# Windowed attention, feed-forward, gated recurrence and feed-forward on eight sequences

A Trainium2 kernel in raw Bass, and a series of changes to it. Each change is traced through the code, then its result is given.

The activations of all eight sequences stay in `x` while the kernel runs a batch loop for windowed attention, a feed-forward pass, a loop over `NT` chunks for the recurrence, and a second feed-forward pass. The sync engine loads constants, weights and activations on `ld_c`, `ld_x` and `ld_w`, shifts `V` into `Vs` in each batch, and stores the result. The tensor engine does transposes and matmuls into eight PSUM banks, the scalar engine does table functions and many of the copies out of PSUM, and the vector engine does statistics, reductions and residual adds. Each engine runs its own stream, and semaphores with running counts, such as `A["xn"]` or `C["bs"]`, order every hand-over. `ini` and `cst` count the memsets, casts and `dconv` products that set buffers up.

## The inputs

The reference program's inputs, by name, type and shape:

~~~text
L0_attn_a_x: float32 [8, 512, 256]
L0_attn_a_Wq: float32 [256, 256]
L0_attn_a_Wkv: float32 [256, 256]
L0_attn_a_Wo: float32 [256, 256]
L0_attn_a_bo: float32 [256]
L0_attn_a_Wo0: float32 [256, 256]
L0_attn_a_bo0: float32 [256]
L0_attn_b_Wr: float32 [256, 256]
L0_attn_b_Wk: float32 [256, 256]
L0_attn_b_Wv: float32 [256, 256]
L0_attn_b_Wg: float32 [256, 256]
L0_attn_b_Wt: float32 [256, 256]
L0_attn_b_Wa: float32 [256, 256]
L0_attn_b_Wb: float32 [256, 256]
L0_attn_b_Wo: float32 [256, 256]
L0_attn_b_conv_w: float32 [256, 1, 4]
L0_attn_b_base_decay: float32 [256]
L0_attn_b_ln_weight: float32 [256]
L0_ffn_w_up: float32 [1024, 256]
L0_ffn_w_down: float32 [256, 1024]
~~~

## The kernel

This version passes the check below. Parts that the changes do not touch are left out, as marked.

~~~python
from contextlib import ExitStack
import numpy as np
import concourse.bass as bass
from concourse import mybir
F32 = mybir.dt.float32
F16 = mybir.dt.float16
BF16 = mybir.dt.bfloat16
ALU = mybir.AluOpType
ACT = mybir.ActivationFunctionType
AXX = mybir.AxisListType.X
B, L, D = 8, 512, 256
P = 128
H, HD = 16, 16
NT = L // P
KD = D // P
SEG = L // 8
FF = 1024
NF = FF // P
LANES = 16
WCH = D * FF // LANES // B
HI_X, HI_H = 2.0 ** 11, 2.0 ** 7
LN_EPS = 1e-5
STEPS = 8
RENORM = 4
CH = P
NB = CH // STEPS
QW, QKK, QKKA, QK, QV = range(5)
def row(ap, n=HD):
    return ap.unsqueeze(1).to_broadcast([P, HD, n])
def col(ap, n=HD):
    return ap.unsqueeze(2).to_broadcast([P, n, HD])
def ij(ap):
    return ap.rearrange("p (i j) -> p i j", j=HD)
def build(nc, a_in, out):
    with ExitStack() as ctx:
        def sem(name):
            return ctx.enter_context(nc.semaphore(name))
        def sb(name, shape, dt=F32, where=ctx):
            return where.enter_context(nc.sbuf_tensor(name, shape, dt))
# ... lines 40 to 48 left out
        dconv = sb("dconv", [P, 4, KD, P])
        decay = sb("decay", [P, HD])
        wup = sb("wup", [P, KD, FF], F16)
        wdn = sb("wdn", [P, NF, D], F16)
        ident = sb("ident", [P, P])
        identh = sb("identh", [P, P], F16)
        identb = sb("identb", [P, P], BF16)
        mask = sb("mask", [P, 2, P], BF16)
        ones = sb("ones", [P, P])
        pad = sb("pad", [P, 1])
        bank = [ctx.enter_context(nc.psum_tensor(f"bank{i}", [P, 512], F32)) for i in range(8)]
        early = ExitStack()
        wraw = sb("wraw", [P, 2, KD * FF], F32, early)
        wneg = sb("wneg", [P, KD * FF], F16, early)
        lane = sb("lane", [2 * LANES, WCH], F32, early)
        carry = sb("carry", [2 * LANES, 1], F32, early)
        lsum = sb("lsum", [P, 2, LANES], F32, early)
        thr = sb("thr", [P, 2, 2], F32, early)
        st = sb("st", [P, NT, 6], F32, early)
        mv = sb("mv", [P, NT, 2], F32, early)
        vv = sb("vv", [P, 2, NT], F32, early)
        sd = sb("sd", [P, 2, NT], F32, early)
        rstd = sb("rstd", [P, NT], F32, early)
        den = sb("den", [P, NT], F32, early)
        xn = sb("xn", [P, NT, D], F32, early)
        mid = ExitStack()
        mask_f = sb("mask_f", [P, 2, P], F32, mid)
        xnT = sb("xnT", [P, KD, L], F32, mid)
        zc = sb("zc", [P, 2 * H, HD], F32, mid)
        zs = sb("zs", [P, 2 * H, HD], F32, mid)
        zr = sb("zr", [P, 2, H, HD], F32, mid)
        qk4 = sb("qk4", [P, 2, H, 4, HD], F16, mid)
        qT = sb("qT", [P, H // 2, L], F16, mid)
        kT = sb("kT", [P, H // 2, SEG + L], F16, mid)
        V = sb("V", [P, NT, H, HD + 1], F32, mid)
        Vs = sb("Vs", [P, NT, H, HD + 1], F32, mid)
        nmax = sb("nmax", [P, 2, 4], F32, mid)
        prob = sb("prob", [P, 2, 4, P], F32, mid)
        probT = sb("probT", [P, 2, 4, P], F32, mid)
        rden = sb("rden", [P, H], F32, mid)
        o_a = sb("o_a", [P, H, HD], F32, mid)
        oT_a = sb("oT_a", [P, KD, P], F32, mid)
        mid.close()
        xh = sb("xh", [P, 2, KD, L], F16, mid)
        h = sb("h", [P, 2, L], F32, mid)
        hh = sb("hh", [P, 2, 2, L], F16, mid)
        hsq = sb("hsq", [P, 2, L], F32, mid)
        ssq = sb("ssq", [P, 2, L], F32, mid)
        ysc = sb("ysc", [P, 3, NT], F32, mid)
        mid.close()
        early.close()
        late = ctx
# ... lines 101 to 107 left out
        R = sb("R", [P, CH + STEPS, 5, HD], F32, late)
        recept = sb("recept", [P, CH, HD], F32, late)
        stg = sb("stg", [P, STEPS, 5, HD], F32, late)
        U = sb("U", [P, STEPS, HD * HD], F32, late)
# ... lines 112 to 127 left out
        otmp = sb("otmp", [P, 2, D], F32, late)
        ld_w, ld_c, ld_x, cst, ini = sem("ld_w"), sem("ld_c"), sem("ld_x"), sem("cst"), sem("ini")
        w_ld, w_abs, w_scan, w_car, w_lan, w_cp, w_tree, w_thr, w_neg, w_q = (
            sem("w_" + n) for n in "ld abs scan car lan cp tree thr neg q".split())
        A = {n: sem("a_" + n) for n in (
            "bs ag ve sd rs xn xt xc pj rp zr v vs hiq lo qt qc kc s mx ex pt pc pv rd on ot oc op x1 x2").split()}
        Fs = [{n: sem(f"f{i}_" + n) for n in (
            "bs ag ve sd dn rs sc xn xt hi lo up g hh hl sq ss sm sr s1 s2 dnm x").split()} for i in range(2)]
        C = {n: sem("c_" + n) for n in (
            "bs ag ve sd rs y yt yc hal cv x1 x2 pj ev tr rc gt fn w1 w2 w3 w4 ka rg").split()}
        S = {n: sem("s_" + n) for n in (
            "u x sq pn rt sg kap z d k wu lam rsum rse stg wl pl sl sgc nl rl sl2 z0").split()}
        O = {n: sem("o_" + n) for n in "rc m1 m2 tr go gt gc pr sq sd dn rs t x".split()}
        st_out = sem("st_out")
        def ffn_pe(pe, i):
# ... lines 143 to 146 left out
            with pe.Fori(0, B) as b:
# ... lines 148 to 178 left out
                for u in range(NT):
                    last = pe.matmul(bank[0][:, u:u + 1], ssq[:, (NF - 1) % 2, u * P:(u + 1) * P], ones[:, 0:1],
                                     start=True, stop=True, skip_group_check=True)
                last.then_inc(f["sm"], 1)
        def ffn_act(act, i):
            f = Fs[i]
            with act.Fori(0, B) as b:
                act.wait_ge(f["ve"], b * 2 + 2)
                act.activation(sd[:, :, :], vv[:, :, :], ACT.Sqrt).then_inc(f["sd"], 1)
                for k in range(KD):
                    act.wait_ge(f["xt"], b * KD + k + 1)
                    act.wait_ge(f["up"], b * NF)
                    act.activation(xh[:, 0, k, :], bank[k][:, :], ACT.Copy).then_inc(f["hi"], 1)
                for n in range(NF):
                    act.wait_ge(f["up"], b * NF + n + 1)
                    if n >= 2:
                        act.wait_ge(f["hl"], b * NF + n - 1)
                    else:
                        act.wait_ge(f["hl"], b * NF)
                    act.activation(h[:, n % 2, :], bank[2 + n % 2][:, :], ACT.Gelu, scale=1.0 / HI_X).then_inc(f["g"], 1)
                    act.wait_ge(f["g"], b * NF + n + 1)
                    if n >= 2:
                        act.wait_ge(f["dnm"], b * NF + n - 1)
                        act.wait_ge(f["ss"], b * NF + n - 1)
                    else:
                        act.wait_ge(f["dnm"], b * NF)
                        act.wait_ge(f["ss"], b * NF)
                    act.activation(hh[:, n % 2, 0, :], h[:, n % 2, :], ACT.Copy, scale=HI_H).then_inc(f["hh"], 1)
                    act.activation(hsq[:, n % 2, :], h[:, n % 2, :], ACT.Square).then_inc(f["sq"], 1)
                act.wait_ge(f["sm"], b + 1)
                act.activation(ysc[:, 0, :], bank[0][:, 0:NT], ACT.Sqrt, scale=1.0 / FF).then_inc(f["sr"], 1)
        def ffn_dve(dve, i):
            f = Fs[i]
            with dve.Fori(0, B) as b:
                n0 = dve.snap(b * NT)
                for u in range(NT):
                    dve.bn_stats(st[:, u, :], x[:, bass.ds(n0 + u, 1), :].squeeze(1)).then_inc(f["bs"], 1)
                dve.wait_ge(f["bs"], b * NT + NT)
                dve.memset(pad[:, :], 0.0)
                for u in range(NT):
                    dve.bn_aggr(mv[:, u, :], st[:, u, :]).then_inc(f["ag"], 1)
                dve.wait_ge(f["ag"], b * NT + NT)
                dve.tensor_scalar(vv[:, 0, :], mv[:, :, 1], LN_EPS, None, ALU.add).then_inc(f["ve"], 1)
                dve.tensor_copy(vv[:, 1, :], mv[:, :, 1]).then_inc(f["ve"], 1)
                dve.wait_ge(f["sd"], b + 1)
                dve.scalar_tensor_tensor(den[:, :], sd[:, 0, :], 1e-8, sd[:, 1, :], ALU.mult, ALU.add).then_inc(f["dn"], 1)
                dve.wait_ge(f["dn"], b + 1)
                dve.reciprocal(rstd[:, :], den[:, :]).then_inc(f["rs"], 1)
                dve.wait_ge(f["rs"], b + 1)
                dve.tensor_scalar(rstd[:, :], rstd[:, :], HI_X, None, ALU.mult).then_inc(f["sc"], 1)
                dve.wait_ge(f["sc"], b + 1)
                dve.wait_ge(f["xt"], b * KD)
                for u in range(NT):
                    dve.tensor_scalar(xn[:, u, :], x[:, bass.ds(n0 + u, 1), :].squeeze(1), mv[:, u, 0:1],
                                      rstd[:, u:u + 1], ALU.subtract, ALU.mult).then_inc(f["xn"], 1)
                for k in range(KD):
                    dve.wait_ge(f["hi"], b * KD + k + 1)
                    dve.tensor_tensor(xh[:, 1, k, :], bank[k][:, :], xh[:, 0, k, :], ALU.subtract).then_inc(f["lo"], 1)
                for n in range(NF):
                    dve.wait_ge(f["hh"], b * NF + n + 1)
                    dve.scalar_tensor_tensor(hh[:, n % 2, 1, :], h[:, n % 2, :], HI_H, hh[:, n % 2, 0, :],
                                             ALU.mult, ALU.subtract).then_inc(f["hl"], 1)
                    dve.wait_ge(f["sq"], b * NF + n + 1)
                    if n == 0:
                        dve.wait_ge(f["sm"], b)
                        dve.tensor_copy(ssq[:, 0, :], hsq[:, 0, :]).then_inc(f["ss"], 1)
                    else:
                        dve.wait_ge(f["ss"], b * NF + n)
                        dve.tensor_tensor(ssq[:, n % 2, :], ssq[:, (n - 1) % 2, :], hsq[:, n % 2, :],
                                          ALU.add).then_inc(f["ss"], 1)
                dve.wait_ge(f["sr"], b + 1)
                dve.tensor_scalar(ysc[:, 1, :], ysc[:, 0, :], 1e-8, HI_H, ALU.add, ALU.mult).then_inc(f["s1"], 1)
                dve.wait_ge(f["s1"], b + 1)
                dve.reciprocal(ysc[:, 2, :], ysc[:, 1, :]).then_inc(f["s2"], 1)
                dve.wait_ge(f["s2"], b + 1)
                dve.wait_ge(f["dnm"], b * NF + NF)
                for u in range(NT):
                    xt = x[:, bass.ds(n0 + u, 1), :].squeeze(1)
                    dve.scalar_tensor_tensor(xt, bank[4 + u][:, 0:D], ysc[:, 2, u:u + 1], xt,
                                             ALU.mult, ALU.add).then_inc(f["x"], 1)
        block = ctx.enter_context(nc.Block())
        @block.sync
        def _(sp):
            sp.dma_start(ident[:, :], a_in["c_ident"]).then_inc(ld_c, 16)
            sp.dma_start(mask_f[:, :, :], a_in["c_mask"]).then_inc(ld_c, 16)
            sp.dma_start(rope[:, :, :, :, :], a_in["c_rope"]).then_inc(ld_c, 16)
            sp.dma_start(x[:, :, :], a_in["x"].rearrange("b (u p) d -> p (b u) d", p=P)).then_inc(ld_x, 16)
            sp.dma_start(wqkv[:, :, :], a_in["wqkv"].rearrange("(k p) n -> p k n", p=P)).then_inc(ld_c, 16)
            sp.dma_start(wo_a[:, :, :, :], a_in["wo_a"].rearrange("w (k p) n -> p w k n", p=P)).then_inc(ld_c, 16)
            for half, b0 in ((slice(0, SEG), "bo0"), (slice(SEG, P), "bo")):
                sp.dma_start(bias_a[half, 0, :], a_in[b0].partition_broadcast(P - SEG)).then_inc(ld_c, 16)
            sp.dma_start(bias_a[:, 1, :], a_in["bo"].partition_broadcast(P)).then_inc(ld_c, 16)
            sp.dma_start(wraw[:, 0, :], a_in["w_up"].rearrange("(k p) n -> p k n", p=P)).then_inc(ld_w, 16)
            sp.dma_start(wraw[:, 1, :], a_in["w_down"].rearrange("(k p) n -> p k n", p=P)).then_inc(ld_w, 16)
            sp.dma_start(wcat[:, :, :], a_in["wcat"].rearrange("(k p) n -> p k n", p=P)).then_inc(ld_w, 16)
            sp.dma_start(wo_b[:, :, :], a_in["wo_b"].rearrange("(k p) n -> p k n", p=P)).then_inc(ld_w, 16)
            sp.dma_start(conv[:, :, :], a_in["conv_w"].rearrange("(k p) n -> p k n", p=P)).then_inc(ld_w, 16)
            sp.dma_start(ln_w[:, :], a_in["ln_weight"].partition_broadcast(P)).then_inc(ld_w, 16)
            for b in range(B):
                sp.dma_start(decay[b * H:(b + 1) * H, :],
                             a_in["base_decay"].rearrange("(h i) -> h i", i=HD)).then_inc(ld_w, 16)
            with sp.Fori(0, B) as b:
                sp.wait_ge(w_car, b + 1)
                sp.dma_start(lane[:, :], a_in["lanes"].rearrange("l (c n) -> l c n", n=WCH)[:, bass.ds(b, 1), :].squeeze(1)
                             ).then_inc(w_ld, 16)
                sp.wait_ge(A["v"], b * NT + NT)
                sp.dma_start(Vs[0:SEG, 1:NT, :, :], V[SEG:P, 0:NT - 1, :, :]).then_inc(A["vs"], 16)
                sp.dma_start(Vs[SEG:P, :, :, :], V[0:SEG, :, :, :]).then_inc(A["vs"], 16)
            ov = out.rearrange("b (u p) d -> p b u d", p=P)
            xv = x[:, :, :].rearrange("p (b u) d -> p b u d", u=NT)
            with sp.Fori(0, B) as b:
                sp.wait_ge(Fs[1]["x"], b * NT + NT)
                sp.dma_start(ov[:, bass.ds(b, 1), :, :], xv[:, bass.ds(b, 1), :, :]).then_inc(st_out, 16)
            sp.wait_ge(st_out, 16 * B)
        NLC, NLW = 16 * 8, 16 * (6 + B)
        @block.tensor
        def _(pe):
            pe.wait_ge(ld_c, NLC)
            pe.wait_ge(ini, 6)
            with pe.Fori(0, B) as b:
                for k in range(KD):
                    if k == 0:
                        pe.wait_ge(A["x1"], b * NT)
                        pe.wait_ge(A["oc"], b * NT)
                    pe.wait_ge(A["xn"], b * NT + NT)
                    for u in range(NT):
                        last = pe.transpose(bank[k][:, u * P:(u + 1) * P], xn[:, u, k * P:(k + 1) * P], ident[:, :])
                    last.then_inc(A["xt"], 1)
                pe.wait_ge(A["xc"], b * KD + KD)
                pe.wait_ge(A["on"], b * NT)
                for u in range(NT + 1):
# ... lines 310 to 316 left out
                    if u >= 1:
# ... lines 318 to 320 left out
                        for w in range(2):
# ... lines 322 to 328 left out
                            for hp in range(H // 2):
                                last = pe.transpose(dst[:, hp, :],
                                                    qk4[:, w, 2 * hp:2 * hp + 2, :, :].rearrange("p a c d -> p (a c d)"),
                                                    identh[:, :])
                            last.then_inc(A["qt"], 1)
                pe.wait_ge(A["qc"], b * NT + NT)
# ... lines 335 to 338 left out
                def heads(v):
                    return [2 * (4 * (v // 2) + i) + v % 2 for i in range(4)]
                for w in range(n_units + 2):
                    if w < n_units:
                        u, v = divmod(w, 4)
                        par = v % 2
                        if w >= 2:
                            pe.wait_ge(A["ex"], b * 16 + w - 1)
                        else:
                            pe.wait_ge(A["ex"], b * 16)
                        sc = bank[6 + w % 2]
                        pe.matmul(sc[:, :].rearrange("p (i t) -> p i t", t=P), identb[:, :],
                                  mask[:, min(u, 1), :].unsqueeze(1).to_broadcast([P, 4, P]),
                                  start=True, stop=False, skip_group_check=True)
                        for i, hd in enumerate(heads(v)):
                            for s in range(2):
                                q0 = u * P + s * SEG
                                last = pe.matmul(sc[s * SEG:(s + 1) * SEG, i * P:(i + 1) * P],
                                          qT[par * 64:par * 64 + 64, hd // 2, q0:q0 + SEG],
                                          kT[par * 64:par * 64 + 64, hd // 2, q0:q0 + P],
                                          start=False, stop=(i == 3), skip_group_check=True)
                        last.then_inc(A["s"], 1)
                    if 1 <= w <= n_units:
                        t = w - 1
                        pe.wait_ge(A["ex"], b * 16 + t + 1)
                        if t >= 2:
                            pe.wait_ge(A["pc"], b * 16 + t - 1)
                        for i in range(4):
                            last = pe.transpose(bank[4 + t % 2][:, i * P:(i + 1) * P], prob[:, t % 2, i, :], ident[:, :])
                        last.then_inc(A["pt"], 1)
                    if w >= 2:
# ... lines 370 to 374 left out
                        for i, hd in enumerate(heads(v)):
                            for s, val in enumerate((Vs, V)):
                                last = pe.matmul(bank[2 + u % 2][s * SEG:(s + 1) * SEG, hd * 17:hd * 17 + 17],
                                                 probT[:, t % 2, i, s * SEG:(s + 1) * SEG], val[:, u, hd, :],
                                                 start=True, stop=True, skip_group_check=True)
                        last.then_inc(A["pv"], 1)
                        if v == 3:
                            pe.wait_ge(A["on"], b * NT + u + 1)
                            pe.wait_ge(A["oc"], b * NT + u)
                            for k in range(KD):
                                last = pe.transpose(bank[0][:, k * P:(k + 1) * P],
                                                    o_a[:, k * 8:(k + 1) * 8, :].rearrange("p h d -> p (h d)"), ident[:, :])
                            last.then_inc(A["ot"], 1)
                            pe.wait_ge(A["oc"], b * NT + u + 1)
                            pe.wait_ge(A["x1"], b * NT + u)
                            parts = ((0, SEG, 0), (SEG, P, 1)) if u == 0 else ((0, P, 1),)
                            for p0, p1, which in parts:
                                for k in range(KD):
                                    last = pe.matmul(bank[1][p0:p1, 0:D], oT_a[:, k, p0:p1], wo_a[:, which, k, :],
                                                     start=(k == 0), stop=(k == KD - 1), skip_group_check=True)
                            last.then_inc(A["op"], 1)
            pe.wait_ge(w_car, B + 1)
            pe.wait_ge(A["mx"], B * 16)
            pe.wait_ge(A["ex"], B * 16)
            pe.transpose(bank[7][:, 0:2 * LANES], carry[:, 0:1].to_broadcast([2 * LANES, P]),
                         ident[0:2 * LANES, 0:2 * LANES]).then_inc(w_lan, 1)
            ffn_pe(pe, 0)
            with pe.Fori(0, NT) as c:
                for b in range(B):
# ... lines 404 to 406 left out
                    for k in range(KD):
                        last = pe.transpose(bank[b % 2][:, k * P:(k + 1) * P], y[:, b % 2, k * P:(k + 1) * P], ident[:, :])
                    last.then_inc(C["yt"], 1)
                    pe.wait_ge(C["yc"], c * B + b + 1)
                    if b >= 2:
                        pe.wait_ge(C["x2"], c * B + b - 1)
                    for k in range(KD):
                        for tap in range(4):
                            last = pe.matmul(bank[2 + b % 2][:, k * P:(k + 1) * P], yT[:, k, b, tap:tap + P],
                                             dconv[:, tap, k, :], start=(tap == 0), stop=(tap == 3),
                                             skip_group_check=True)
                    last.then_inc(C["cv"], 1)
                pe.wait_ge(C["x2"], c * B + B)
# ... lines 420 to 443 left out
                pe.wait_ge(S["z0"], c + 1)
                pe.matmul(bank[0][:, 0:P], ident[:, :], U[:, STEPS - 1, 0:P], start=True, stop=True).then_inc(S["rsum"], 1)
                with pe.Fori(0, NB) as m:
                    for g in range(2):
# ... lines 448 to 458 left out
                for g in range(4):
                    for e in range(4):
                        last = pe.transpose(bank[4 + g][:, e * P:(e + 1) * P], ov[:, :, 4 * g + e], ident[:, :])
                    last.then_inc(O["tr"], 1)
                for b in range(B):
# ... lines 464 to 467 left out
                    for k in range(KD):
                        last = pe.transpose(bank[b % 2][:, k * P:(k + 1) * P], go[:, b, k * P:(k + 1) * P], ident[:, :])
                    last.then_inc(O["gt"], 1)
                    pe.wait_ge(O["gc"], c * B + b + 1)
# ... lines 472 to 481 left out
        def _(act):
            with act.Fori(0, B) as b:
# ... lines 484 to 487 left out
                for k in range(KD):
                    act.wait_ge(A["xt"], b * KD + k + 1)
                    act.activation(xnT[:, k, :], bank[k][:, :], ACT.Copy).then_inc(A["xc"], 1)
                act.wait_ge(A["pv"], b * 16)
                act.wait_ge(A["s"], b * 16)
                for u in range(NT):
# ... lines 494 to 496 left out
                    act.activation(V[:, u, :, 0:HD], zr[:, 1, :, :], ACT.Copy).then_inc(A["v"], 1)
                    act.activation(qk4[:, 0, :, 0:4:2, :], zr[:, 0, :, :].unsqueeze(2).to_broadcast([P, H, 2, HD]),
                                   ACT.Copy).then_inc(A["hiq"], 1)
                    act.activation(qk4[:, 1, :, 0:2, :], zr[:, 1, :, :].unsqueeze(2).to_broadcast([P, H, 2, HD]),
                                   ACT.Copy).then_inc(A["hiq"], 1)
                    act.wait_ge(A["qt"], b * 2 * NT + 2 * u + 1)
# ... lines 503 to 514 left out
                    if w >= 5 and (w - 5) % 4 == 0:
                        u = (w - 5) // 4
                        act.wait_ge(A["ot"], b * NT + u + 1)
                        act.wait_ge(A["op"], b * NT + u)
                        act.activation(oT_a[:, :, :], bank[0][:, 0:D].rearrange("p (k t) -> p k t", t=P),
                                       ACT.Copy).then_inc(A["oc"], 1)
            ffn_act(act, 0)
            act.wait_ge(ld_w, NLW)
            act.activation(decay[:, :], decay[:, :], ACT.Exp, scale=-1.0).then_inc(C["fn"], 1)
            act.wait_ge(ini, 9)
            with act.Fori(0, NT) as c:
                act.wait_ge(C["ve"], c + 1)
                act.activation(ve_b[:, 1, :], ve_b[:, 0, :], ACT.Sqrt).then_inc(C["sd"], 1)
                for b in range(B):
                    act.wait_ge(C["yt"], c * B + b + 1)
                    act.wait_ge(C["hal"], c + 1)
                    act.activation(yT[:, :, b, 3:3 + P], bank[b % 2][:, 0:D].rearrange("p (k t) -> p k t", t=P),
                                   ACT.Copy).then_inc(C["yc"], 1)
                for q in range(8):
# ... lines 534 to 595 left out
        @block.vector
        def _(dve):
            dve.memset(ones[:, :], 1.0).then_inc(cst, 1)
            dve.memset(V[:, :, :, :], 1.0).then_inc(ini, 1)
            dve.memset(Vs[:, :, :, :], 0.0).then_inc(ini, 1)
            dve.memset(kT[:, :, 0:SEG], 0.0).then_inc(ini, 1)
            dve.memset(carry[:, :], 0.0).then_inc(w_car, 1)
            dve.wait_ge(ld_w, NLW)
            dve.wait_ge(ld_c, NLC)
            for half, full in ((identh[:, :], ident[:, :]), (identb[:, :], ident[:, :]), (mask[:, :, :], mask_f[:, :, :])):
                dve.tensor_copy(half, full).then_inc(ini, 1)
            for tap in range(4):
                for k in range(KD):
                    dve.tensor_scalar(dconv[:, tap, k, :], ident[:, :], conv[:, k, tap:tap + 1], 0.1,
                                      ALU.mult, ALU.mult).then_inc(cst, 1)
            dve.wait_ge(ld_x, 16)
            dve.wait_ge(ini, 6)
            with dve.Fori(0, B) as b:
                n0 = dve.snap(b * NT)
                dve.wait_ge(w_abs, b + 1)
                dve.wait_ge(w_car, b + 1)
                dve.tensor_tensor_scan(lane[:, :], lane[:, :], lane[:, :], carry[:, 0:1], ALU.add,
                                       ALU.max).then_inc(w_scan, 1)
                dve.wait_ge(w_scan, b + 1)
                dve.tensor_copy(carry[:, :], lane[:, WCH - 1:WCH]).then_inc(w_car, 1)
                for u in range(NT):
                    dve.bn_stats(st[:, u, :], x[:, bass.ds(n0 + u, 1), :].squeeze(1)).then_inc(A["bs"], 1)
                dve.wait_ge(A["bs"], b * NT + NT)
                dve.memset(pad[:, :], 0.0)
                for u in range(NT):
                    dve.bn_aggr(mv[:, u, :], st[:, u, :]).then_inc(A["ag"], 1)
                dve.wait_ge(A["ag"], b * NT + NT)
                dve.tensor_scalar(vv[:, 0, :], mv[:, :, 1], LN_EPS, None, ALU.add).then_inc(A["ve"], 1)
                dve.wait_ge(A["sd"], b + 1)
                dve.reciprocal(rstd[:, :], sd[:, 0, :]).then_inc(A["rs"], 1)
                dve.wait_ge(A["rs"], b + 1)
                for u in range(NT):
                    dve.tensor_scalar(xn[:, u, :], x[:, bass.ds(n0 + u, 1), :].squeeze(1), mv[:, u, 0:1],
                                      rstd[:, u:u + 1], ALU.subtract, ALU.mult).then_inc(A["xn"], 1)
                dve.wait_ge(A["s"], b * 16)
                for u in range(NT):
# ... lines 637 to 655 left out
                    for w, (hi, lo) in enumerate(((slice(0, 4, 2), slice(1, 4, 2)), (slice(0, 2), slice(2, 4)))):
                        dve.wait_ge(A["hiq"], b * 2 * NT + 2 * u + w + 1)
                        if w == 0:
                            dve.wait_ge(A["zr"], b * NT + u + 1)
                        dve.tensor_tensor(qk4[:, w, :, lo, :], zr[:, w, :, :].unsqueeze(2).to_broadcast([P, H, 2, HD]),
                                          qk4[:, w, :, hi, :], ALU.subtract).then_inc(A["lo"], 1)
                    dve.wait_ge(A["qt"], b * 2 * NT + 2 * u + 2)
                    dve.tensor_copy(kT[:, :, SEG + u * P:SEG + (u + 1) * P],
                                    bank[5][:, :].bitcast(F16).rearrange("p (h t) -> p h t", t=P)).then_inc(A["kc"], 1)
                for w in range(NT * 4 + 4):
                    if w < NT * 4:
# ... lines 667 to 669 left out
                        dve.tensor_reduce(nmax[:, w % 2, :], bank[6 + w % 2][:, :].rearrange("p (i t) -> p i t", t=P),
                                          AXX, ALU.max, negate=True).then_inc(A["mx"], 1)
                    if 1 <= w <= NT * 4:
                        t = w - 1
                        dve.wait_ge(A["pt"], b * 16 + t + 1)
                        if t >= 2:
                            dve.wait_ge(A["pv"], b * 16 + t - 1)
                        dve.tensor_copy(probT[:, t % 2, :, :],
                                        bank[4 + t % 2][:, :].rearrange("p (i t) -> p i t", t=P)).then_inc(A["pc"], 1)
                    if w >= 5 and (w - 5) % 4 == 0 or w == NT * 4 + 1:
                        u = (w - 5) // 4
                        dve.wait_ge(A["pv"], b * 16 + 4 * u + 4)
                        o17 = bank[2 + u % 2][:, 0:H * 17].rearrange("p (h d) -> p h d", d=17)
                        dve.reciprocal(rden[:, :], o17[:, :, HD]).then_inc(A["rd"], 1)
# ... lines 684 to 690 left out
                        dve.wait_ge(A["x1"], b * NT + u + 1)
                        dve.tensor_tensor(xt, xt, bias_a[:, min(u, 1), :], ALU.add).then_inc(A["x2"], 1)
            dve.wait_ge(w_lan, 1)
            dve.tensor_copy(lsum[:, :, :], bank[7][:, 0:2 * LANES].rearrange("p (w l) -> p w l", l=LANES)).then_inc(w_cp, 1)
            dve.wait_ge(w_cp, 1)
            for n, half in enumerate((8, 4, 2, 1)):
                if n:
                    dve.wait_ge(w_tree, n)
                dve.tensor_tensor(lsum[:, :, 0:half], lsum[:, :, 0:half], lsum[:, :, half:2 * half],
                                  ALU.add).then_inc(w_tree, 1)
            dve.wait_ge(w_tree, 4)
# ... lines 702 to 710 left out
                                         wneg[:, :], ALU.is_gt, ALU.subtract).then_inc(w_q, 1)
            dve.wait_ge(A["x2"], B * NT)
            ffn_dve(dve, 0)
            dve.memset(U[:, STEPS - 1, :], 0.0).then_inc(ini, 1)
            dve.memset(sg[:, :, :], 1.0 / LN_EPS).then_inc(ini, 1)
            dve.memset(lam[:, :], 1.0).then_inc(ini, 1)
            dve.memset(R[:, CH:, :, :], 0.0).then_inc(cst, 1)
            dve.memset(yT[:, :, :, P:P + 3], 0.0).then_inc(cst, 1)
            dve.wait_ge(cst, 11)
            dve.wait_ge(ini, 9)
            with dve.Fori(0, NT) as c:
                xb = x[:, :, :].rearrange("p (b u) d -> p b u d", u=NT)[:, :, bass.ds(c, 1), :].squeeze(2)
                dve.wait_ge(C["x2"], c * B)
                dve.tensor_copy(yT[:, :, :, 0:3], yT[:, :, :, P:P + 3]).then_inc(C["hal"], 1)
                for b in range(B):
                    dve.bn_stats(st_b[:, b, :], xb[:, b, :]).then_inc(C["bs"], 1)
                dve.wait_ge(C["bs"], c * B + B)
                dve.memset(pad[:, :], 0.0)
                for b in range(B):
                    dve.bn_aggr(mv_b[:, b, :], st_b[:, b, :]).then_inc(C["ag"], 1)
                dve.wait_ge(C["ag"], c * B + B)
                dve.tensor_scalar(ve_b[:, 0, :], mv_b[:, :, 1], LN_EPS, None, ALU.add).then_inc(C["ve"], 1)
                dve.wait_ge(C["sd"], c + 1)
                dve.reciprocal(ve_b[:, 2, :], ve_b[:, 1, :]).then_inc(C["rs"], 1)
                dve.wait_ge(C["rs"], c + 1)
                for b in range(B + 1):
                    if b < B:
# ... lines 738 to 760 left out
                dve.wait_ge(C["fn"], 1)
                dve.tensor_tensor(wv, wv, decay[:, :].unsqueeze(1).to_broadcast([P, CH, HD]), ALU.mult).then_inc(C["w3"], 1)
                dve.wait_ge(C["w3"], c + 1)
                dve.tensor_scalar(wv, wv, 0.01, 0.99, ALU.max, ALU.min).then_inc(C["w4"], 1)
                dve.tensor_copy(sgl, lam[:, :]).then_inc(S["z0"], 1)
                with dve.Fori(0, NB) as m:
# ... lines 767 to 846 left out
                    dve.wait_ge(O["rs"], c * B + b + 1)
                    dve.wait_ge(O["x"], c * B + b)
                    dve.scalar_tensor_tensor(otmp[:, b % 2, :], bank[2 + b % 2][:, 0:D], oss[:, 2, b:b + 1], ln_w[:, :],
                                             ALU.mult, ALU.mult).then_inc(O["t"], 1)
                    dve.wait_ge(O["t"], c * B + b + 1)
                    dve.tensor_tensor(xb[:, b, :], xb[:, b, :], otmp[:, b % 2, :], ALU.add).then_inc(O["x"], 1)
            dve.wait_ge(O["x"], NT * B)
            ffn_dve(dve, 1)
def constants():
    eye = np.eye(P, dtype=np.float32)
    m = np.zeros((P, 2, P), np.float32)
    q = np.arange(P)[:, None] % SEG
    k = np.arange(P)[None, :]
    m[:, 1, :] = np.where((k >= SEG) & (k - SEG > q), -(2.0 ** 120), 0.0)
    m[:, 0, :] = m[:, 1, :]
    m[0:SEG, 0, 0:SEG] = -(2.0 ** 120)
    inv = (1.0 / np.float32(10000.0) ** (np.arange(0, HD, 2, dtype=np.float32) / np.float32(HD))).astype(np.float32)
    ang = np.arange(L, dtype=np.float32)[:, None] * inv[None, :]
    cos = np.cos(ang.astype(np.float64))
    sin = np.sin(ang.astype(np.float64))
    t = np.zeros((L, 2, 2, HD))
    for w, scale in enumerate((HD ** -0.5, 1.0)):
        t[:, 0, w, :] = np.concatenate([cos, cos], -1) * scale
        t[:, 1, w, :] = np.concatenate([-sin, sin], -1) * scale
    t = t.reshape(NT, P, 2, 2, HD).transpose(1, 0, 2, 3, 4)
    return {"c_ident": eye, "c_mask": m, "c_rope": np.ascontiguousarray(t.astype(np.float32))}
def layout(inputs):
    g = {k: np.asarray(v) for k, v in inputs.items()}
    a, b, f = "L0_attn_a_", "L0_attn_b_", "L0_ffn_"
    cat = np.concatenate([g[b + n].T for n in ("Wr", "Wk", "Wv", "Wt", "Wa", "Wb", "Wg")], axis=1)
    return {
        "x": g[a + "x"], "wqkv": np.concatenate([g[a + "Wq"], g[a + "Wkv"]], axis=1),
        "wo_a": np.stack([g[a + "Wo0"], g[a + "Wo"]]), "bo": g[a + "bo"], "bo0": g[a + "bo0"],
        "wcat": cat, "wo_b": g[b + "Wo"].T, "conv_w": g[b + "conv_w"].reshape(D, 4),
        "base_decay": g[b + "base_decay"], "ln_weight": g[b + "ln_weight"],
        "lanes": np.concatenate([g[f + n].reshape(-1, LANES).T for n in ("w_up", "w_down")]),
        "w_up": g[f + "w_up"].T, "w_down": g[f + "w_down"].T,
    }
def kernel(**inputs):
    import concourse.bacc as _bacc
    from concourse.bass_utils import run_bass_kernel_spmd as _run
    nc = _bacc.Bacc("TRN2", target_bir_lowering=False, num_devices=1)
    arrays, args = {}, {}
    for name, a in {**layout(inputs), **constants()}.items():
        a = np.ascontiguousarray(a)
        arrays["in_" + name] = a
        args[name] = nc.dram_tensor("in_" + name, a.shape, mybir.dt.from_np(a.dtype), kind="ExternalInput").ap()
    out = nc.dram_tensor("out_x", (B, L, D), F32, kind="ExternalOutput").ap()
    build(nc, args, out)
    r = _run(nc, [arrays], core_ids=[0])
    return r.results[0]["out_x"]
~~~

## The check

Each version is built for the chip and then run in the instruction-level simulator with its race detector on. The run must end, and the outputs must be finite and agree with the reference within bounds. A version can fail by a data race (a PSUM bank conflict among them), a semaphore race, a deadlock, NaN or inf, wrong values, a read of memory that it has not written, or a refusal by the build. The simulator fills memory that was never written with NaN and refuses most reads of bytes that still belong to an earlier tile.

## Change 1, to the kernel above

~~~diff
--- before.py
+++ after.py
@@ -72,7 +72,6 @@
         den = sb("den", [P, NT], F32, early)
         xn = sb("xn", [P, NT, D], F32, early)
         mid = ExitStack()
-        mask_f = sb("mask_f", [P, 2, P], F32, mid)
         xnT = sb("xnT", [P, KD, L], F32, mid)
         zc = sb("zc", [P, 2 * H, HD], F32, mid)
         zs = sb("zs", [P, 2 * H, HD], F32, mid)
@@ -260,7 +259,9 @@
         @block.sync
         def _(sp):
             sp.dma_start(ident[:, :], a_in["c_ident"]).then_inc(ld_c, 16)
-            sp.dma_start(mask_f[:, :, :], a_in["c_mask"]).then_inc(ld_c, 16)
+            sp.dma_start(mask[:, :, :], a_in["c_mask"]).then_inc(ld_c, 16)
+            sp.dma_start(identb[:, :], a_in["c_identb"]).then_inc(ld_c, 16)
+            sp.dma_start(identh[:, :], a_in["c_identh"]).then_inc(ld_c, 16)
             sp.dma_start(rope[:, :, :, :, :], a_in["c_rope"]).then_inc(ld_c, 16)
             sp.dma_start(x[:, :, :], a_in["x"].rearrange("b (u p) d -> p (b u) d", p=P)).then_inc(ld_x, 16)
             sp.dma_start(wqkv[:, :, :], a_in["wqkv"].rearrange("(k p) n -> p k n", p=P)).then_inc(ld_c, 16)
@@ -290,11 +291,10 @@
                 sp.wait_ge(Fs[1]["x"], b * NT + NT)
                 sp.dma_start(ov[:, bass.ds(b, 1), :, :], xv[:, bass.ds(b, 1), :, :]).then_inc(st_out, 16)
             sp.wait_ge(st_out, 16 * B)
-        NLC, NLW = 16 * 8, 16 * (6 + B)
+        NLC, NLW = 16 * 10, 16 * (6 + B)
         @block.tensor
         def _(pe):
             pe.wait_ge(ld_c, NLC)
-            pe.wait_ge(ini, 6)
             with pe.Fori(0, B) as b:
                 for k in range(KD):
                     if k == 0:
@@ -521,7 +521,7 @@
             ffn_act(act, 0)
             act.wait_ge(ld_w, NLW)
             act.activation(decay[:, :], decay[:, :], ACT.Exp, scale=-1.0).then_inc(C["fn"], 1)
-            act.wait_ge(ini, 9)
+            act.wait_ge(ini, 6)
             with act.Fori(0, NT) as c:
                 act.wait_ge(C["ve"], c + 1)
                 act.activation(ve_b[:, 1, :], ve_b[:, 0, :], ACT.Sqrt).then_inc(C["sd"], 1)
@@ -602,14 +602,12 @@
             dve.memset(carry[:, :], 0.0).then_inc(w_car, 1)
             dve.wait_ge(ld_w, NLW)
             dve.wait_ge(ld_c, NLC)
-            for half, full in ((identh[:, :], ident[:, :]), (identb[:, :], ident[:, :]), (mask[:, :, :], mask_f[:, :, :])):
-                dve.tensor_copy(half, full).then_inc(ini, 1)
             for tap in range(4):
                 for k in range(KD):
                     dve.tensor_scalar(dconv[:, tap, k, :], ident[:, :], conv[:, k, tap:tap + 1], 0.1,
                                       ALU.mult, ALU.mult).then_inc(cst, 1)
             dve.wait_ge(ld_x, 16)
-            dve.wait_ge(ini, 6)
+            dve.wait_ge(ini, 3)
             with dve.Fori(0, B) as b:
                 n0 = dve.snap(b * NT)
                 dve.wait_ge(w_abs, b + 1)
@@ -717,7 +715,7 @@
             dve.memset(R[:, CH:, :, :], 0.0).then_inc(cst, 1)
             dve.memset(yT[:, :, :, P:P + 3], 0.0).then_inc(cst, 1)
             dve.wait_ge(cst, 11)
-            dve.wait_ge(ini, 9)
+            dve.wait_ge(ini, 6)
             with dve.Fori(0, NT) as c:
                 xb = x[:, :, :].rearrange("p (b u) d -> p b u d", u=NT)[:, :, bass.ds(c, 1), :].squeeze(2)
                 dve.wait_ge(C["x2"], c * B)
@@ -853,6 +851,7 @@
             dve.wait_ge(O["x"], NT * B)
             ffn_dve(dve, 1)
 def constants():
+    import ml_dtypes
     eye = np.eye(P, dtype=np.float32)
     m = np.zeros((P, 2, P), np.float32)
     q = np.arange(P)[:, None] % SEG
@@ -869,7 +868,8 @@
         t[:, 0, w, :] = np.concatenate([cos, cos], -1) * scale
         t[:, 1, w, :] = np.concatenate([-sin, sin], -1) * scale
     t = t.reshape(NT, P, 2, 2, HD).transpose(1, 0, 2, 3, 4)
-    return {"c_ident": eye, "c_mask": m, "c_rope": np.ascontiguousarray(t.astype(np.float32))}
+    return {"c_ident": eye, "c_identb": eye.astype(ml_dtypes.bfloat16), "c_identh": eye.astype(np.float16),
+            "c_mask": m.astype(ml_dtypes.bfloat16), "c_rope": np.ascontiguousarray(t.astype(np.float32))}
 def layout(inputs):
     g = {k: np.asarray(v) for k, v in inputs.items()}
     a, b, f = "L0_attn_a_", "L0_attn_b_", "L0_ffn_"
~~~

The change loads `mask`, `identb` and `identh` by DMA in their final dtypes instead of casting them on the vector engine, drops `mask_f`, and adjusts the `ld_c` and `ini` counts. Two things are to be checked: whether every wait on `ld_c` and `ini` names a count that its increments can reach, and whether the tensor engine reads `kT`, `V` and `Vs` only after their memsets.

Ten loads now carry `.then_inc(ld_c, 16)`: `ident`, `mask`, `identb`, `identh`, `rope`, `wqkv`, `wo_a` and three parts of `bias_a`. They sum to 160, and `NLC` is `16 * 10`, so a wait at `NLC` is met only when all ten have landed. `ini` gets three increments from the memsets of `V`, `Vs` and `kT`, and three more from `U`, `sg` and `lam` after `ffn_dve(dve, 0)`. `dve.wait_ge(ini, 3)` stands behind the first three. Both waits for 6 come after the first feed-forward pass, and the vector engine issues all six increments before its own. Every count is reachable.

The tensor engine's first transpose stands behind `pe.wait_ge(A["xn"], b * NT + NT)`. The vector engine raises `A["xn"]` only after `dve.wait_ge(ini, 3)`, so the memsets of `V`, `Vs` and `kT` are complete before any tensor read of them. `identh`, `identb` and `mask` are covered by `pe.wait_ge(ld_c, NLC)`, and 1, 0 and -(2.0 ** 120) are exact in the new source dtypes.

Verdict: it passes the check.

Result: the version passed the check.

## Change 2, on top of change 1

~~~diff
--- before.py
+++ after.py
@@ -55,7 +55,6 @@
         identb = sb("identb", [P, P], BF16)
         mask = sb("mask", [P, 2, P], BF16)
         ones = sb("ones", [P, P])
-        pad = sb("pad", [P, 1])
         bank = [ctx.enter_context(nc.psum_tensor(f"bank{i}", [P, 512], F32)) for i in range(8)]
         early = ExitStack()
         wraw = sb("wraw", [P, 2, KD * FF], F32, early)
@@ -213,7 +212,6 @@
                 for u in range(NT):
                     dve.bn_stats(st[:, u, :], x[:, bass.ds(n0 + u, 1), :].squeeze(1)).then_inc(f["bs"], 1)
                 dve.wait_ge(f["bs"], b * NT + NT)
-                dve.memset(pad[:, :], 0.0)
                 for u in range(NT):
                     dve.bn_aggr(mv[:, u, :], st[:, u, :]).then_inc(f["ag"], 1)
                 dve.wait_ge(f["ag"], b * NT + NT)
@@ -283,6 +281,7 @@
                 sp.dma_start(lane[:, :], a_in["lanes"].rearrange("l (c n) -> l c n", n=WCH)[:, bass.ds(b, 1), :].squeeze(1)
                              ).then_inc(w_ld, 16)
                 sp.wait_ge(A["v"], b * NT + NT)
+                sp.wait_ge(A["pv"], b * 16)
                 sp.dma_start(Vs[0:SEG, 1:NT, :, :], V[SEG:P, 0:NT - 1, :, :]).then_inc(A["vs"], 16)
                 sp.dma_start(Vs[SEG:P, :, :, :], V[0:SEG, :, :, :]).then_inc(A["vs"], 16)
             ov = out.rearrange("b (u p) d -> p b u d", p=P)
@@ -347,16 +346,16 @@
                         else:
                             pe.wait_ge(A["ex"], b * 16)
                         sc = bank[6 + w % 2]
-                        pe.matmul(sc[:, :].rearrange("p (i t) -> p i t", t=P), identb[:, :],
-                                  mask[:, min(u, 1), :].unsqueeze(1).to_broadcast([P, 4, P]),
-                                  start=True, stop=False, skip_group_check=True)
                         for i, hd in enumerate(heads(v)):
                             for s in range(2):
                                 q0 = u * P + s * SEG
-                                last = pe.matmul(sc[s * SEG:(s + 1) * SEG, i * P:(i + 1) * P],
+                                pe.matmul(sc[s * SEG:(s + 1) * SEG, i * P:(i + 1) * P],
                                           qT[par * 64:par * 64 + 64, hd // 2, q0:q0 + SEG],
                                           kT[par * 64:par * 64 + 64, hd // 2, q0:q0 + P],
-                                          start=False, stop=(i == 3), skip_group_check=True)
+                                          start=(i == 0), stop=False, skip_group_check=True)
+                        last = pe.matmul(sc[:, :].rearrange("p (i t) -> p i t", t=P), identb[:, :],
+                                         mask[:, min(u, 1), :].unsqueeze(1).to_broadcast([P, 4, P]),
+                                         start=False, stop=True, skip_group_check=True)
                         last.then_inc(A["s"], 1)
                     if 1 <= w <= n_units:
                         t = w - 1
@@ -619,7 +618,6 @@
                 for u in range(NT):
                     dve.bn_stats(st[:, u, :], x[:, bass.ds(n0 + u, 1), :].squeeze(1)).then_inc(A["bs"], 1)
                 dve.wait_ge(A["bs"], b * NT + NT)
-                dve.memset(pad[:, :], 0.0)
                 for u in range(NT):
                     dve.bn_aggr(mv[:, u, :], st[:, u, :]).then_inc(A["ag"], 1)
                 dve.wait_ge(A["ag"], b * NT + NT)
@@ -723,7 +721,6 @@
                 for b in range(B):
                     dve.bn_stats(st_b[:, b, :], xb[:, b, :]).then_inc(C["bs"], 1)
                 dve.wait_ge(C["bs"], c * B + B)
-                dve.memset(pad[:, :], 0.0)
                 for b in range(B):
                     dve.bn_aggr(mv_b[:, b, :], st_b[:, b, :]).then_inc(C["ag"], 1)
                 dve.wait_ge(C["ag"], c * B + B)
~~~

The change removes `pad` and its memsets, adds a wait on `A["pv"]` before the `Vs` copies, and issues the mask matmul after the score matmuls. Two things are to be checked: whether the `start` flags make each part of `sc` hold its own score plus the mask, and whether the `A["bs"]`, `f["bs"]` and `C["bs"]` waits alone order `bn_aggr` after `bn_stats`.

Each `sc` is one bank of four 128-column score blocks. At `i == 0` two matmuls with `start=True` write partitions 0 to 63 and 64 to 127. The Trainium skill, page "PSUM — Partial Sum Buffer", says such a matmul clears the written bits of the whole bank on the 32-partition quadrants it writes. The two therefore clear quadrants 0-1 and 2-3, and neither disturbs the other. For `i` from 1 to 3 the bits of the next 128 columns are clear, so `start=False` overwrites. The mask matmul then finds all 512 columns set on all partitions and adds. `A["s"]` rises on that matmul.

Every `bn_stats` increments its semaphore on completion. `A["bs"]` and `f["bs"]` gain 4 per trip against `b * NT + NT`, and `C["bs"]` gains 8 against `c * B + B`. So all rows of statistics are written before `bn_aggr` starts, and no printed line reads `pad`.

`sp.wait_ge(A["pv"], b * 16)` asks only for the 16 units of each earlier batch, whose `Vs` copies are already issued.

Verdict: it passes the check.

Result: the version passed the check.

## Change 3, on top of change 1

~~~diff
--- before.py
+++ after.py
@@ -291,7 +291,7 @@
                 sp.wait_ge(Fs[1]["x"], b * NT + NT)
                 sp.dma_start(ov[:, bass.ds(b, 1), :, :], xv[:, bass.ds(b, 1), :, :]).then_inc(st_out, 16)
             sp.wait_ge(st_out, 16 * B)
-        NLC, NLW = 16 * 10, 16 * (6 + B)
+        NLC, NLW = 16 * 8, 16 * (6 + B)
         @block.tensor
         def _(pe):
             pe.wait_ge(ld_c, NLC)
~~~

The change sets `NLC`, the count at which engines wait on `ld_c`, to 16 * 8 instead of 16 * 10. Two things are to be checked: whether `ld_c` at `NLC` means that every constant and weight the tensor engine reads has landed, and whether the vector engine's reads of `ident` and `bias_a` are ordered after their loads.

Ten loads carry `.then_inc(ld_c, 16)`, in this order: `ident`, `mask`, `identb`, `identh`, `rope`, `wqkv`, `wo_a`, two halves of `bias_a[half, 0, :]`, and `bias_a[:, 1, :]`. Together they give 160, while `NLC` is now 128. The sync engine issues them with no wait between. The Trainium skill, page "DMA: Bandwidth & Descriptors", says that completion is not FIFO per issuing engine and that transfers in flight on one semaphore fill each other's count. So 128 can come from the first eight loads, from the last eight without `ident` and `mask`, or from parts of all ten. `pe.wait_ge(ld_c, NLC)` passes with no fixed set landed, and the first transposes read `ident` behind it.

The vector engine's `ld_c` wait names the same count. `dve.wait_ge(ld_c, NLC)` is its only printed wait on the semaphore before it reads `ident` for `dconv` and later `bias_a`, whose last two loads are the ninth and tenth. The tensor engine meets the fault, because its wait opens its block while the vector engine's stands behind `dve.wait_ge(ld_w, NLW)`.

Verdict: it fails with a semaphore race.

Result: the version failed with a semaphore race.

~~~text
SemaphoreRace: PE (I-127) waits for semaphore $101 ld_c >= 128, which can be met by SP (I-52) (incremented it to 16), SP (I-53) (incremented it to 32), SP (I-54) (incremented it to 48), SP (I-55) (incremented it to 64), SP (I-56) (incremented it to 80), SP (I-58) (incremented it to 96), SP (I-59) (incremented it to 112), SP (I-60) (incremented it to 128) and also by SP (I-54) (incremented it to 48), SP (I-55) (incremented it to 64), SP (I-56) (incremented it to 80), SP (I-58) (incremented it to 96), SP (I-59) (incremented it to 112), SP (I-60) (incremented it to 128), SP (I-61) (incremented it to 144), SP (I-62) (incremented it to 160): on hardware the wait may pass after either.
~~~

## Change 4, on top of change 2

~~~diff
--- before.py
+++ after.py
@@ -290,10 +290,11 @@
                 sp.wait_ge(Fs[1]["x"], b * NT + NT)
                 sp.dma_start(ov[:, bass.ds(b, 1), :, :], xv[:, bass.ds(b, 1), :, :]).then_inc(st_out, 16)
             sp.wait_ge(st_out, 16 * B)
-        NLC, NLW = 16 * 10, 16 * (6 + B)
+        NLC, NLW = 16 * 8, 16 * (6 + B)
         @block.tensor
         def _(pe):
             pe.wait_ge(ld_c, NLC)
+            pe.wait_ge(ini, 6)
             with pe.Fori(0, B) as b:
                 for k in range(KD):
                     if k == 0:
~~~

The change sets `NLC` to 16 * 8 and adds a wait for `ini` to reach 6 on the tensor engine before its batch loop. Two things are to be checked: whether `ld_c` at `NLC` means that all loads on that semaphore have landed, and whether `ini` can reach 6 without any work from the tensor engine's batch loop.

The version it starts from puts ten transfers on `ld_c`, each adding 16, for 160 in all. `mask`, `identb` and `identh` are separate loads among them. With `NLC` at 128, `pe.wait_ge(ld_c, NLC)` is satisfied by any increments that add up to eight loads' worth. All ten are issued back to back and may complete in any order, so the two missing loads can be the last two parts of `bias_a`, or `ident` and `mask`. The wait may pass after different sets, and it orders no particular buffer before the tensor engine's reads of `ident`, `wo_a` or `identb`.

`ini` holds a second fault. Its printed increments are three memsets before the vector engine's batch loop and three after `ffn_dve(dve, 0)`. The loop between needs the tensor engine, for example at `dve.wait_ge(A["qt"], b * 2 * NT + 2 * u + 2)`. So `pe.wait_ge(ini, 6)` would hold at 3 for ever.

The ambiguous `ld_c` wait is met first, because it is the line directly ahead of the `ini` wait in the same stream.

Verdict: it fails with a semaphore race.

Result: the version failed with a semaphore race.

~~~text
SemaphoreRace: PE (I-129) waits for semaphore $101 ld_c >= 128, which can be met by SP (I-52) (incremented it to 16), SP (I-53) (incremented it to 32), SP (I-54) (incremented it to 48), SP (I-55) (incremented it to 64), SP (I-56) (incremented it to 80), SP (I-58) (incremented it to 96), SP (I-59) (incremented it to 112), SP (I-60) (incremented it to 128) and also by SP (I-54) (incremented it to 48), SP (I-55) (incremented it to 64), SP (I-56) (incremented it to 80), SP (I-58) (incremented it to 96), SP (I-59) (incremented it to 112), SP (I-60) (incremented it to 128), SP (I-61) (incremented it to 144), SP (I-62) (incremented it to 160): on hardware the wait may pass after either.
~~~

## Change 5, to the kernel above

~~~diff
--- before.py
+++ after.py
@@ -717,7 +717,7 @@
             dve.memset(R[:, CH:, :, :], 0.0).then_inc(cst, 1)
             dve.memset(yT[:, :, :, P:P + 3], 0.0).then_inc(cst, 1)
             dve.wait_ge(cst, 11)
-            dve.wait_ge(ini, 9)
+            dve.wait_ge(ini, 6)
             with dve.Fori(0, NT) as c:
                 xb = x[:, :, :].rearrange("p (b u) d -> p b u d", u=NT)[:, :, bass.ds(c, 1), :].squeeze(2)
                 dve.wait_ge(C["x2"], c * B)
@@ -725,7 +725,6 @@
                 for b in range(B):
                     dve.bn_stats(st_b[:, b, :], xb[:, b, :]).then_inc(C["bs"], 1)
                 dve.wait_ge(C["bs"], c * B + B)
-                dve.memset(pad[:, :], 0.0)
                 for b in range(B):
                     dve.bn_aggr(mv_b[:, b, :], st_b[:, b, :]).then_inc(C["ag"], 1)
                 dve.wait_ge(C["ag"], c * B + B)
~~~

The change lowers the vector engine's `ini` wait before its last chunk loop from 9 to 6 and removes that loop's memset of `pad`. Two things are to be checked: whether the memsets of `U`, `sg` and `lam` are ordered before every read of those buffers, and whether the wait on `C["bs"]` alone orders `bn_aggr` after the writes of `st_b`.

`ini` reaches 6 before the vector engine's batch loop, from three memsets and three casts. The memsets of `U`, `sg` and `lam` make it 7, 8 and 9, so `dve.wait_ge(ini, 6)` no longer covers them. `act.wait_ge(ini, 9)` still stands ahead of the scalar engine's chunk loop, and only inside that loop does `C["sd"]` rise. The vector engine's `dve.wait_ge(C["sd"], c + 1)` therefore implies that all nine are complete. Its printed read of `lam`, `dve.tensor_copy(sgl, lam[:, :])`, comes after that wait. The tensor engine reads `U[:, STEPS - 1, 0:P]` behind `pe.wait_ge(S["z0"], c + 1)`, which that copy raises. Ahead of `C["sd"]` the loop's printed lines touch only `yT`, `x`, `st_b`, `mv_b` and `ve_b`.

Eight `bn_stats` each add 1 to `C["bs"]`, and the wait is `c * B + B`. The Trainium skill, page "VectorE: DVE Perf Modes", counts a semaphore between two vector instructions as enough to remove a stale read. `bn_aggr` thus sees all eight rows of `st_b` without the memset between.

Verdict: it passes the check.

Result: the version passed the check.

## Change 6, on top of change 1

~~~diff
--- before.py
+++ after.py
@@ -607,7 +607,7 @@
                     dve.tensor_scalar(dconv[:, tap, k, :], ident[:, :], conv[:, k, tap:tap + 1], 0.1,
                                       ALU.mult, ALU.mult).then_inc(cst, 1)
             dve.wait_ge(ld_x, 16)
-            dve.wait_ge(ini, 3)
+            dve.wait_ge(ini, 6)
             with dve.Fori(0, B) as b:
                 n0 = dve.snap(b * NT)
                 dve.wait_ge(w_abs, b + 1)
~~~

The change raises the vector engine's `ini` wait before its first batch loop from 3 to 6. Two things are to be checked: whether six increments of `ini` are issued by instructions that can run before that wait, and whether the memsets of `V`, `Vs` and `kT` are complete before the batch loop uses those buffers.

In the version it starts from, six printed lines increment `ini`, all on the vector engine. Three are the memsets of `V`, `Vs` and `kT` at the top of its block. The other three are the memsets of `U`, `sg` and `lam`, which follow `ffn_dve(dve, 0)` and so the whole batch loop. Between the first group and the wait, the `dconv` loop adds to `cst`, and `identh`, `identb` and `mask` arrive by DMA on `ld_c`. At `dve.wait_ge(ini, 6)` the count is therefore 3. The fourth increment comes later in the same in-order stream, so the vector engine holds for an instruction that it can issue only after passing this wait.

The memsets of `V`, `Vs` and `kT` do complete, since the count of 3 is exactly theirs, but the batch loop is never entered. `A["xn"]` stays at 0, so `pe.wait_ge(A["xn"], b * NT + NT)` holds the tensor engine, since it needs 4. The scalar engine's copies then lack `A["xt"]`, and the sync engine's `sp.wait_ge(A["v"], b * NT + NT)` is never met.

Verdict: it deadlocks.

Result: the version deadlocked.

~~~text
DeadlockException: Deadlock detected!
simulate(): machine quiescent with 22 timeline(s) still parked — deadlock:
  Core 0: DVE waits for an instruction of its own.
  The program has branches, so an instruction said to be still to come may never run.
  Core 0: DVE is stuck at I-2543 (RegisterMove, just after kernel.py:607): ini (Sem104) is 3 and must be >= 6. DVE I-3047 (Memset, kernel
~~~

## Change 7, on top of change 1

~~~diff
--- before.py
+++ after.py
@@ -72,6 +72,7 @@
         den = sb("den", [P, NT], F32, early)
         xn = sb("xn", [P, NT, D], F32, early)
         mid = ExitStack()
+        mask_f = sb("mask_f", [P, 2, P], F32, mid)
         xnT = sb("xnT", [P, KD, L], F32, mid)
         zc = sb("zc", [P, 2 * H, HD], F32, mid)
         zs = sb("zs", [P, 2 * H, HD], F32, mid)
@@ -283,6 +284,7 @@
                 sp.dma_start(lane[:, :], a_in["lanes"].rearrange("l (c n) -> l c n", n=WCH)[:, bass.ds(b, 1), :].squeeze(1)
                              ).then_inc(w_ld, 16)
                 sp.wait_ge(A["v"], b * NT + NT)
+                sp.wait_ge(A["pv"], b * 16)
                 sp.dma_start(Vs[0:SEG, 1:NT, :, :], V[SEG:P, 0:NT - 1, :, :]).then_inc(A["vs"], 16)
                 sp.dma_start(Vs[SEG:P, :, :, :], V[0:SEG, :, :, :]).then_inc(A["vs"], 16)
             ov = out.rearrange("b (u p) d -> p b u d", p=P)
@@ -607,7 +609,7 @@
                     dve.tensor_scalar(dconv[:, tap, k, :], ident[:, :], conv[:, k, tap:tap + 1], 0.1,
                                       ALU.mult, ALU.mult).then_inc(cst, 1)
             dve.wait_ge(ld_x, 16)
-            dve.wait_ge(ini, 3)
+            dve.wait_ge(ini, 6)
             with dve.Fori(0, B) as b:
                 n0 = dve.snap(b * NT)
                 dve.wait_ge(w_abs, b + 1)
@@ -723,7 +725,6 @@
                 for b in range(B):
                     dve.bn_stats(st_b[:, b, :], xb[:, b, :]).then_inc(C["bs"], 1)
                 dve.wait_ge(C["bs"], c * B + B)
-                dve.memset(pad[:, :], 0.0)
                 for b in range(B):
                     dve.bn_aggr(mv_b[:, b, :], st_b[:, b, :]).then_inc(C["ag"], 1)
                 dve.wait_ge(C["ag"], c * B + B)
~~~

The change allocates `mask_f` again, adds an `A["pv"]` wait before the `Vs` copies, raises the vector engine's first `ini` wait to 6, and drops one memset of `pad`. Two things are to be checked: whether the `A["pv"]` count is reachable when the sync engine waits for it, and whether `ini` can reach 6 before the vector engine's batch loop.

`A["pv"]` rises once per unit on the tensor engine, 16 times per batch. The new `sp.wait_ge(A["pv"], b * 16)` asks for 0 in trip 0, and later for the units of earlier batches, which use `Vs` copies already issued. The scalar engine has the same `act.wait_ge(A["pv"], b * 16)` ahead of its writes of `V`, so `A["v"]` at `b * NT + NT` already implies the count. This wait adds no circle. `mask_f` is allocated but never read or written, and the `C["bs"]` wait still separates `bn_stats` from `bn_aggr`.

`ini` is 3 when the vector engine comes to its batch loop: one each for the memsets of `V`, `Vs` and `kT`. The casts that once raised it are absent from the version this starts from. The next increment is the memset of `U`, after the batch loop and `ffn_dve(dve, 0)` in the same stream. With `dve.wait_ge(ini, 6)` ahead of the loop, the vector engine waits on its own later memsets. `A["xn"]` stays at 0, so the tensor engine stops too.

Verdict: it deadlocks.

Result: the version deadlocked.

~~~text
DeadlockException: Deadlock detected!
simulate(): machine quiescent with 22 timeline(s) still parked — deadlock:
  Core 0: DVE waits for an instruction of its own.
  The program has branches, so an instruction said to be still to come may never run.
  Core 0: DVE is stuck at I-2546 (RegisterMove, just after kernel.py:609): ini (Sem104) is 3 and must be >= 6. DVE I-3050 (Memset, kernel
~~~

## Change 8, to the kernel above

~~~diff
--- before.py
+++ after.py
@@ -609,7 +609,7 @@
                     dve.tensor_scalar(dconv[:, tap, k, :], ident[:, :], conv[:, k, tap:tap + 1], 0.1,
                                       ALU.mult, ALU.mult).then_inc(cst, 1)
             dve.wait_ge(ld_x, 16)
-            dve.wait_ge(ini, 6)
+            dve.wait_ge(ini, 3)
             with dve.Fori(0, B) as b:
                 n0 = dve.snap(b * NT)
                 dve.wait_ge(w_abs, b + 1)
@@ -621,7 +621,6 @@
                 for u in range(NT):
                     dve.bn_stats(st[:, u, :], x[:, bass.ds(n0 + u, 1), :].squeeze(1)).then_inc(A["bs"], 1)
                 dve.wait_ge(A["bs"], b * NT + NT)
-                dve.memset(pad[:, :], 0.0)
                 for u in range(NT):
                     dve.bn_aggr(mv[:, u, :], st[:, u, :]).then_inc(A["ag"], 1)
                 dve.wait_ge(A["ag"], b * NT + NT)
~~~

The change lowers the vector engine's `ini` wait before its first batch loop from 6 to 3 and removes that loop's memset of `pad`. Two things are to be checked: whether every reader of `identh`, `identb` and `mask` is ordered after the copies that fill them, and whether the wait on `A["bs"]` alone orders `bn_aggr` after the writes of `st`.

Before the vector engine's batch loop `ini` gets six increments: the memsets of `V`, `Vs` and `kT`, then the casts into `identh`, `identb` and `mask`. The remaining three come after `ffn_dve(dve, 0)`, so a count of 6 ahead of that point means exactly the first six. The printed readers of the three cast buffers are all on the tensor engine: `identh` in the `qk4` transposes, `identb` and `mask` in the matmul that opens each score group. That engine still has `pe.wait_ge(ini, 6)` ahead of its loop, so the casts are complete before any such read. The vector engine's printed loop reads none of the three. Its wait for 3 covers the memsets, since its queue is strict FIFO and they are the first to increment.

Each of four `bn_stats` adds 1 to `A["bs"]` on completion, and `dve.wait_ge(A["bs"], b * NT + NT)` needs all four of the trip. The first `bn_aggr` therefore starts with every row of `st` written. The `pad` memset supplied no data to it.

Verdict: it passes the check.

Result: the version passed the check.
